# A change to a kernel

A Trainium2 kernel in raw Bass. Each change is traced through the code before it is run; then its result is given, and at the end why.

## The inputs

From the reference program:

~~~python
kernel_name = 'mk_macaron_d1_jaxref_r8_f735e7'
_drawn_inputs = setup_inputs
def setup_inputs(seed: int=0):
    np.random.seed(seed)
    _w = jnp.asarray
    def _L0_attn_setup():
        import jax, jax.numpy as jnp
        import numpy as np
        D_MODEL = 128
        N_HEADS = 16
        D_HEAD = D_MODEL // N_HEADS
        EPS = 1e-06
        B, N = (1, 256)
        def _phi(x):
            return jax.nn.elu(x) + 1.0
        def _split_heads(y, b, n):
            return y.reshape(b, n, N_HEADS, D_HEAD).transpose(0, 2, 1, 3)
        key = jax.random.key(seed)
        ks = jax.random.split(key, 10)
        s = 1.0 / np.sqrt(D_MODEL)
        return {'x': jax.random.normal(ks[0], (B, N, D_MODEL), dtype=jnp.float32), 'mask': jnp.tril(jnp.ones((N, N), dtype=bool)), 'Wq': jax.random.normal(ks[1], (D_MODEL, D_MODEL), dtype=jnp.float32) * s, 'bq': jax.random.normal(ks[2], (D_MODEL,), dtype=jnp.float32) * s, 'Wk': jax.random.normal(ks[3], (D_MODEL, D_MODEL), dtype=jnp.float32) * s, 'bk': jax.random.normal(ks[4], (D_MODEL,), dtype=jnp.float32) * s, 'Wv': jax.random.normal(ks[5], (D_MODEL, D_MODEL), dtype=jnp.float32) * s, 'bv': jax.random.normal(ks[6], (D_MODEL,), dtype=jnp.float32) * s, 'Wo': jax.random.normal(ks[7], (D_MODEL, D_MODEL), dtype=jnp.float32) * s, 'bo': jax.random.normal(ks[8], (D_MODEL,), dtype=jnp.float32) * s}
    _L0_attn_in = _L0_attn_setup()
    def _L0_ffn_setup():
        import jax, jax.numpy as jnp
        import numpy as np
        NUM_EXPERTS = 8
        TOP_K = 2
        B, S, D, DF = (4, 256, 128, 512)
        key = jax.random.key(seed)
        ks = jax.random.split(key, 5)
        scale_in = 1.0 / np.sqrt(D)
        scale_ff = 1.0 / np.sqrt(DF)
        return {'x': jax.random.normal(ks[0], (B, S, D), dtype=jnp.float32), 'Wg': jax.random.normal(ks[1], (D, NUM_EXPERTS), dtype=jnp.float32) * scale_in, 'W1': jax.random.normal(ks[2], (NUM_EXPERTS, D, DF), dtype=jnp.float32) * scale_in, 'b1': jnp.zeros((NUM_EXPERTS, DF), dtype=jnp.float32), 'W2': jax.random.normal(ks[3], (NUM_EXPERTS, DF, D), dtype=jnp.float32) * scale_ff, 'b2': jnp.zeros((NUM_EXPERTS, D), dtype=jnp.float32)}
    _L0_ffn_in = _L0_ffn_setup()
    _d = {'L0_attn_x': _L0_attn_in['x'], 'L0_attn_mask': _L0_attn_in['mask'], 'L0_attn_Wq': _L0_attn_in['Wq'], 'L0_attn_bq': _L0_attn_in['bq'], 'L0_attn_Wk': _L0_attn_in['Wk'], 'L0_attn_bk': _L0_attn_in['bk'], 'L0_attn_Wv': _L0_attn_in['Wv'], 'L0_attn_bv': _L0_attn_in['bv'], 'L0_attn_Wo': _L0_attn_in['Wo'], 'L0_attn_bo': _L0_attn_in['bo'], 'L0_ffn_Wg': _L0_ffn_in['Wg'], 'L0_ffn_W1': _L0_ffn_in['W1'], 'L0_ffn_b1': _L0_ffn_in['b1'], 'L0_ffn_W2': _L0_ffn_in['W2'], 'L0_ffn_b2': _L0_ffn_in['b2']}
    _x0 = _d['L0_attn_x']
    _d['L0_attn_x'] = jax.random.normal(jax.random.fold_in(jax.random.key(seed), 1), (1, 2048, 128), dtype=_x0.dtype)
    del _x0
    return _d
def setup_inputs(seed=0):
    import zlib
    import numpy as np
    out = dict(_drawn_inputs(seed))
    spreads = {'L0_ffn_b1': (0.0, 0.1), 'L0_ffn_b2': (0.0, 0.1)}
    factors = {'L0_attn_bq': 22.089, 'L0_attn_bk': 26.072, 'L0_attn_Wq': 3.116}
    for name, (base, spread) in spreads.items():
        noise = np.random.default_rng([zlib.crc32(name.encode()), seed]).standard_normal(out[name].shape)
        drawn = base * np.exp(spread * noise) if base else spread * noise
        out[name] = jnp.asarray(drawn.astype(out[name].dtype))
    for name, factor in factors.items():
        out[name] = (out[name] * factor).astype(out[name].dtype)
    return out
~~~

## The kernel

This version passes the check below. Parts that the changes do not touch are left out, as marked.

~~~python
from contextlib import ExitStack
import concourse.bass as bass
from concourse import mybir
F32 = mybir.dt.float32
F32R = mybir.dt.float32r
BF16 = mybir.dt.bfloat16
I32 = mybir.dt.int32
U32 = mybir.dt.uint32
ALU = mybir.AluOpType
ACT = mybir.ActivationFunctionType
AX = mybir.AxisListType
P = 128
RING = 3
def at_least(eng, sem, value):
    if isinstance(value, int) and value <= 0:
        return
    eng.wait_ge(sem, value)
def macaron_kernel(nc, x_d, Wa, ba, Wg, W1b, W2, b2, out_d):
    T, D = x_d.shape[1], x_d.shape[2]
    E, DF = W2.shape[0], W2.shape[1]
    H, DH = 16, D // 16
    NT = T // P
    FC = DF // P
    TOPK = 2
    NS = (TOPK * T + E * (P - 1)) // P
    QD = 3 * D
    VE = DH + 1
    LN_EPS, ATT_EPS = 1e-5, 1e-6
    CH = 4
    WARM_COUNTS, WARM_HOTS, WARM_INVERSE, WARM_EXPERTS, WARM_ATTENTION, WARM_PROJECT = 8, 4, 4, 8, 9, 4
    NC = NT // CH
    KT = TOPK * NT
    HOTS = ((0, 8), (8, 16), (16, 20))
    ACT_Q, POOL_Q = 20, 30
    assert D == P and NS % RING == 0 and T & (T - 1) == 0
    with ExitStack() as ctx:
        def sb(name, shape, dt=F32):
            return ctx.enter_context(nc.sbuf_tensor(name, shape, dt))
        def sem(name):
            return ctx.enter_context(nc.semaphore(name))
        banks = ctx.enter_context(nc.psum_tensor("banks", [P, 8, 512], F32))
# ... lines 42 to 48 left out
        before = sb("before", [P, E, E])
        head_mask = sb("head_mask", [P, VE, H])
        slot_no = sb("slot_no", [P, NS])
        lane_no = sb("lane_no", [P, P], BF16)
# ... lines 53 to 116 left out
        hi_hot = sb("hi_hot", [P, TOPK * NT, NS], BF16)
        hi_val = sb("hi_val", [P, TOPK * NT, 2, NS], BF16)
        back = sb("back", [P, 2 * NS])
        row_f = sb("row_f", [P, NS])
        empty = sb("empty", [P, NS])
        dst_row = sb("dst_row", [P, NS], I32)
        src_row = sb("src_row", [P, NS], I32)
        top = sb("top", [P, TOPK, NT])
        gap = sb("gap", [P, NT])
        gap_exp = sb("gap_exp", [P, NT])
        gap_den = sb("gap_den", [P, NT])
        half_w = sb("half_w", [P, TOPK, NT])
        xg = sb("xg", [P, RING, P])
        xgT = sb("xgT", [P, RING, P])
        h_pre = sb("h_pre", [P, RING, DF])
        h_act = sb("h_act", [P, RING, DF])
        y_tile = sb("y_tile", [P, RING, P])
        y_back = sb("y_back", [P, TOPK, NT, P])
        xa = sb("xa", [P, 2, P])
        xaT = sb("xaT", [P, 2, P])
        neg = sb("neg", [P, 2, 2 * P])
        expo = sb("expo", [P, 2, 2 * P])
        qk = sb("qk", [P, 2, 2 * P])
        vx = sb("vx", [P, 2, VE, H])
        qT = sb("qT", [P, 2, P])
        kv = sb("kv", [P, 2, DH, P])
        state = sb("state", [P, H * VE])
        prod = sb("prod", [P, VE * P])
        local = sb("local", [P, VE, H])
        nd = sb("nd", [P, VE, H])
        den = sb("den", [P, H])
        rden = sb("rden", [P, H])
        merged = sb("merged", [P, 2, P])
        mT = sb("mT", [P, 2, P])
        xn_rows = [nc.dram_tensor(f"xn_rows{f}", [T, D], F32).ap() for f in range(2)]
        y_rows = [nc.dram_tensor(f"y_rows{f}", [TOPK * T + NS * P, D], F32).ap() for f in range(2)]
        x_in = [sem(f"x_in{c}") for c in range(NC)]
        wg_in, w2_in, b2_in, attn_in = map(sem, ("wg_in", "w2_in", "b2_in", "attn_in"))
        w1b_in = [sem(f"w1b_in{r}") for r in range(RING)]
        experts_ready, expert_w_ready = sem("experts_ready"), sem("expert_w_ready")
        b2_blk_ready, w_all_ready, w_allT_ps, w_allT_sb = map(
            sem, ("b2_blk_ready", "w_all_ready", "w_allT_ps", "w_allT_sb"))
        b2_ps, b2_added, x_mid = sem("b2_ps"), sem("b2_added"), sem("x_mid")
        const_step, consts, blank_ready = sem("const_step"), sem("consts"), sem("blank_ready")
        center_ready, fold_ps, fold_sb, bo_added = map(sem, ("center_ready", "fold_ps", "fold_sb", "bo_added"))
        shift_step = sem("shift_step")
        dve_step = sem("dve_step")
        var_ready, std_ready, shift_ready = sem("var_ready"), sem("std_ready"), sem("shift_ready")
        xn_ready, xn_stored = sem("xn_ready"), sem("xn_stored")
        xnT_ps, xnT_sb, logits_ps = sem("xnT_ps"), sem("xnT_sb"), sem("logits_ps")
        chosen_ready, counts_ps, before_ps = sem("chosen_ready"), sem("counts_ps"), sem("before_ps")
        stats_ready = sem("stats_ready")
        att_var, att_rstd, ln3_root, ln3_step, ln3_ready = map(
            sem, ("att_var", "att_rstd", "ln3_root", "ln3_step", "ln3_ready"))
        hi_ready, pair_ready = sem("hi_ready"), sem("pair_ready")
        x_first, inter_ps = sem("x_first"), sem("inter_ps")
        hot_ready, back_ps, table_ready = sem("hot_ready"), sem("back_ps"), sem("table_ready")
        lo_ready, off_ready, act_hot_ready = sem("lo_ready"), sem("off_ready"), sem("act_hot_ready")
        gap_ready, gap_exp_ready = sem("gap_ready"), sem("gap_exp_ready")
        gathered = [sem(f"gathered{r}") for r in range(RING)]
        scattered = [sem(f"scattered{r}") for r in range(RING)]
        xg_ps, xg_sb, h_ps, h_biased, h_gelu = map(sem, ("xg_ps", "xg_sb", "h_ps", "h_biased", "h_gelu"))
        y_ps, y_sb = map(sem, ("y_ps", "y_sb"))
        y_loaded = [[sem(f"y_loaded{k}_{c}") for c in range(NC)] for k in range(TOPK)]
        xa_sb, xa_ps, xaT_sb, qkv_ps = map(sem, ("xa_sb", "xa_ps", "xaT_sb", "qkv_ps"))
        neg_sb, exp_sb, v_sb, phi_sb = map(sem, ("neg_sb", "exp_sb", "v_sb", "phi_sb"))
        qT_ps, qT_sb, kv_sb, prefix_ps = map(sem, ("qT_ps", "qT_sb", "kv_sb", "prefix_ps"))
        state_ps, state_sb = map(sem, ("state_ps", "state_sb"))
        prod_sb, local_sb, nd_sb, den_sb, rden_sb = map(sem, ("prod_sb", "local_sb", "nd_sb", "den_sb", "rden_sb"))
        merged_sb, m_ps, mT_sb, proj_ps, x_attn = map(sem, ("merged_sb", "m_ps", "mT_sb", "proj_ps", "x_attn"))
        x_final, out_stored = sem("x_final"), sem("out_stored")
        spare_ready = sem("spare_ready")
        xg_bank = banks[:, 0, 0:P]
        def y_bank(r): return banks[:, 5 + r, 0:P]
        def h_bank(r): return banks[:, 2 + r, :]
        w_allT_bank = banks[:, 1, 0:P]
        def xnT_bank(c): return banks[:, 2 + c, :]
        PARTS = (((0, NT // 2), (NT // 2, NT)), ((0, NT - 2), (NT - 2, NT)))
        def logit_bank(f, k):
            bank, first = (((6, 0), (0, 0)), ((3, H * VE), (0, 0)))[f][k]
            return banks[:, bank, first:first + NT * E]
        def parts_done(f, k):
            return len(PARTS[0]) * f + k + 1
        before_bank = banks[:, 7, 0:NT * E]
        count_bank = banks[:, 1, 0:E]
        back_bank = banks[:, 0, 0:2 * NS]
        prefix_bank = banks[:, 0:3, 0:VE // 3 * P]
        qkv_bank = banks[:, 4, 0:QD]
        xa_bank, qT_bank, xn_bank = banks[:, 5, 0:P], banks[:, 5, P:2 * P], banks[:, 4, QD:QD + P]
        def xn_tail_bank(t): return banks[:, (1, 2, 4, 5)[t % 4], 0:P]
        inter_bank = banks[:, 3, 0:H * VE]
        proj_bank, m_bank = banks[:, 6, 0:P], banks[:, 6, P:2 * P]
        state_bank = banks[:, 7, 0:H * VE]
        def slots(eng, body):
            for r in range(RING):
                body(r, r)
            with eng.Fori(1, NS // RING - 1) as j:
                for r in range(RING):
                    body(j * RING + r, r)
            for r in range(RING):
                body(NS - RING + r, r)
# ... lines 218 to 243 left out
                def stage(i, r):
                    e = sp.value_load(expert_i[0:1, bass.ds(i, 1)], min_val=0, max_val=E - 1)
                    at_least(sp, h_ps, base + i - RING + 1)
                    at_least(sp, h_biased, base + i - RING + 1)
                    sp.dma_start(w1b[:, r, :], W1b[bass.ds(e, 1), :, :].rearrange("a p n -> (a p) n")).then_inc(w1b_in[r], 16)
# ... lines 249 to 262 left out
        def _(pool):
# ... lines 264 to 267 left out
            g.memset(before[:, :, :], 1.0).then_inc(const_step, 1)
            g.memset(head_mask[:, :, :], 1.0).then_inc(const_step, 1)
            pool.wait_ge(const_step, 5)
            g.affine_select(out=ident[:, :], in_=ident[:, :], compare_op=ALU.not_equal, fill=1.0, base=0,
                            pattern=[[-1, P]], channel_multiplier=1).then_inc(consts, 1)
# ... lines 273 to 284 left out
            g.affine_select(out=tri[:, :], in_=tri[:, :], compare_op=ALU.is_ge, fill=0.0, base=0,
                            pattern=[[1, P]], channel_multiplier=-1).then_inc(consts, 1)
            g.affine_select(out=head_mask[:, :, :], in_=head_mask[:, :, :], compare_op=ALU.is_ge, fill=0.0, base=0,
                            pattern=[[0, VE], [-DH, H]], channel_multiplier=1).then_inc(const_step, 1)
            pool.wait_ge(const_step, 6)
            g.affine_select(out=head_mask[:, :, :], in_=head_mask[:, :, :], compare_op=ALU.is_ge, fill=0.0,
                            base=DH - 1, pattern=[[0, VE], [DH, H]], channel_multiplier=-1).then_inc(consts, 1)
            g.memset(tile_mask[:, :], 1.0).then_inc(const_step, 1)
            pool.wait_ge(const_step, 7)
            g.affine_select(out=tile_mask[:, :], in_=tile_mask[:, :], compare_op=ALU.is_ge, fill=0.0, base=0,
                            pattern=[[-E, NT]], channel_multiplier=1).then_inc(const_step, 1)
            pool.wait_ge(const_step, 8)
            g.affine_select(out=tile_mask[:, :], in_=tile_mask[:, :], compare_op=ALU.is_ge, fill=0.0, base=E - 1,
                            pattern=[[E, NT]], channel_multiplier=-1).then_inc(const_step, 1)
# ... lines 299 to 304 left out
            g.memset(center[:, :], -1.0 / D).then_inc(const_step, 1)
            pool.wait_ge(const_step, 15)
            g.affine_select(out=center[:, :], in_=center[:, :], compare_op=ALU.not_equal, fill=1.0 - 1.0 / D, base=0,
                            pattern=[[-1, P]], channel_multiplier=1).then_inc(center_ready, 1)
            g.memset(vx[:, :, :, :], 1.0).then_inc(consts, 1)
            g.memset(state[:, :], 0.0).then_inc(consts, 1)
            pool.wait_ge(b2_in, 16 * NT)
            g.tensor_tensor(b2_blk[:, :, :], b2_rep[:, :].unsqueeze(1).to_broadcast([P, NT, P]),
                            tile_mask[:, :].unsqueeze(2).to_broadcast([P, NT, P]), ALU.mult).then_inc(b2_blk_ready, 1)
            def ffn_moves(f):
                for a in range(0, KT, KT // 4):
                    pool.wait_ge(hi_ready, 2 * f + 2 * a // KT + 1)
                    b = a + KT // 4
                    g.tensor_tensor(hi_val[:, a:b, 1, :], hi_hot[:, a:b, :],
                                    pair_no[:, a:b].unsqueeze(2).to_broadcast([P, KT // 4, NS]), ALU.mult).then_inc(pair_ready, 1)
                for q in range(POOL_Q, KT):
                    g.tensor_scalar(lo_hot[:, q, :], lane_no[:, :], lo_f[:, q:q + 1], None,
                                    ALU.is_equal).then_inc(pair_ready, 1)
                pool.wait_ge(xn_stored, 16 * NC * (f + 1))
                pool.wait_ge(table_ready, f + 1)
                lag = 7
                for n in range(NS + lag):
                    if n < NS:
                        at_least(pool, xg_ps, NS * f + n - RING + 1)
                        g.indirect_dma_start(
                            out=xg[:, n % RING, :], out_offset=None, in_=xn_rows[f][:, :],
# ... lines 331 to 333 left out
                    if i >= 0:
                        pool.wait_ge(y_sb, NS * f + i + 1)
                        g.indirect_dma_start(
                            out=y_rows[f][:, :],
# ... lines 338 to 340 left out
            def reciprocal_root(k, a, b):
                pool.wait_ge(att_var, k + 1)
                g.tensor_tensor(rstd[:, a:b], var[:, a:b], minus_half[:, a:b], ALU.pow).then_inc(att_rstd, 1)
            ffn_moves(0)
            reciprocal_root(0, 0, CH)
            def outer(i):
                r = i % 2
                pool.wait_ge(phi_sb, i + 1)
                pool.wait_ge(v_sb, i + 1)
                at_least(pool, prefix_ps, i - 1)
                k4 = qk[:, r, P:2 * P].rearrange("p (h d) -> p h d", h=H).unsqueeze(1).to_broadcast([P, DH, H, DH])
                v4 = vx[:, r, 0:DH, :].unsqueeze(3).to_broadcast([P, DH, H, DH])
                o4 = kv[:, r, :, :].rearrange("p e (h d) -> p e h d", h=H)
                g.tensor_tensor(o4, k4, v4, ALU.mult).then_inc(kv_sb, 1)
            def ln3_moments(b):
                t = b * CH
                pool.wait_ge(stats_ready, NT + t + CH)
                at_least(pool, ln3_ready, b)
                st = stats[:, t:t + CH, :]
                g.tensor_tensor(halves_3[:, :, :], st[:, :, 1:3], st[:, :, 4:6], ALU.add).then_inc(ln3_step, 1)
                g.tensor_tensor(apart_3[:, :], st[:, :, 1], st[:, :, 4], ALU.subtract).then_inc(ln3_step, 1)
                pool.wait_ge(ln3_step, b * 7 + 2)
                g.tensor_tensor(halves_3[:, :, :], halves_3[:, :, :], halves_scale[:, :, :], ALU.mult).then_inc(ln3_step, 1)
                g.tensor_tensor(apart_quarter_3[:, :], apart_3[:, :], quarter[:, :], ALU.mult).then_inc(ln3_step, 1)
                pool.wait_ge(ln3_step, b * 7 + 4)
                g.tensor_tensor(apart_3[:, :], apart_3[:, :], apart_quarter_3[:, :], ALU.mult).then_inc(ln3_step, 1)
                g.tensor_tensor(var_3[:, :], halves_3[:, :, 1], eps[:, :], ALU.add).then_inc(ln3_step, 1)
                pool.wait_ge(ln3_step, b * 7 + 6)
                g.tensor_tensor(var_3[:, :], var_3[:, :], apart_3[:, :], ALU.add).then_inc(ln3_step, 1)
            def ln3_roots(b):
                t = b * CH
                pool.wait_ge(ln3_step, b * 7 + 7)
                g.tensor_tensor(rstd_3[:, t:t + CH], var_3[:, :], minus_half[:, 0:CH], ALU.pow).then_inc(ln3_root, 1)
                pool.wait_ge(ln3_root, b + 1)
                g.tensor_tensor(shift_3[:, t:t + CH], halves_3[:, :, 0], rstd_3[:, t:t + CH], ALU.mult).then_inc(ln3_ready, 1)
            def add_bo(j):
                pool.wait_ge(xa_sb, 2 * j + 2)
                x2 = x[:, 2 * j:2 * j + 2, :]
                g.tensor_tensor(x2, x2, w_fold[:, QD:].unsqueeze(1).to_broadcast([P, 2, P]), ALU.add).then_inc(bo_added, 1)
            for i in range(NT):
                outer(i)
                if i == 0:
                    reciprocal_root(1, CH, NT)
                    pool.wait_ge(fold_sb, 2)
                if i % 2 == 0:
                    add_bo(i // 2)
                if i > CH and i % CH == 3:
                    ln3_moments(i // CH - 1)
                if i > 2 * CH and i % CH == 1:
                    ln3_roots(i // CH - 2)
            ln3_roots(NC - 2)
            ln3_moments(NC - 1)
            ln3_roots(NC - 1)
            ffn_moves(1)
        @block.scalar
        def _(act):
            s = nc.scalar
            def ffn(f):
                if f == 0:
                    for half in range(2):
                        act.wait_ge(var_ready, half + 1)
                        cols = slice(half * NT // 2, (half + 1) * NT // 2)
                        s.activation(std[:, cols], var[:, cols], ACT.Sqrt).then_inc(std_ready, 1)
                        for c in range(half * NC // 2, (half + 1) * NC // 2):
                            act.wait_ge(xnT_ps, c + 1)
                            s.copy(xnT[:, c * CH * P:(c + 1) * CH * P], xnT_bank(c)).then_inc(xnT_sb, 1)
                if f == 0:
                    act.wait_ge(fold_ps, 1)
                    s.copy(wg_mid[:, :], banks[:, 1, 0:E]).then_inc(fold_sb, 1)
                    s.copy(w_fold[:, :], banks[:, 7, :]).then_inc(fold_sb, 1)
                act.wait_ge(lo_ready, f + 1)
                for q in range(ACT_Q, POOL_Q):
                    ins = s.activation(off[:, q - ACT_Q, :], lane_no[:, :], ACT.Square, scale=-1.0,
                                       bias=lo_f[:, q:q + 1])
                ins.then_inc(off_ready, 1)
                act.wait_ge(off_ready, f + 1)
                s.activation(lo_hot[:, ACT_Q:POOL_Q, :], off[:, :, :], ACT.Relu, scale=-1.0,
                             bias=tri[:, P - 1:P]).then_inc(act_hot_ready, 1)
# ... lines 419 to 423 left out
                def rows(i, r):
                    act.wait_ge(xg_ps, base + i + 1)
                    at_least(act, h_ps, base + i - RING + 1)
                    s.copy(xgT[:, r, :], xg_bank).then_inc(xg_sb, 1)
                def step(i, r, lead=True):
                    if lead:
                        rows(i + 2, (r + 2) % RING)
                    act.wait_ge(h_biased, base + i + 1)
                    at_least(act, y_ps, base + i - RING + 1)
                    s.activation(h_act[:, r, :], h_pre[:, r, :], ACT.Gelu_apprx_tanh).then_inc(h_gelu, 1)
# ... lines 434 to 444 left out
                act.wait_ge(w_allT_ps, f + 1)
                s.copy(w_allT[:, :], w_allT_bank).then_inc(w_allT_sb, 1)
            ffn(0)
            def norm_3(t):
                act.wait_ge(ln3_ready, t // CH + 1)
                s.activation(xn[:, t, :], x[:, t, :], ACT.Identity,
                             bias=shift_3[:, t:t + 1], scale=rstd_3[:, t:t + 1]).then_inc(xn_ready, 1)
            def turned_3(t, bank):
                act.wait_ge(xnT_ps, NC + t + 1)
                s.copy(xnT[:, (t % 2) * P:(t % 2 + 1) * P], bank).then_inc(xnT_sb, 1)
            def norm(i):
                if i == CH:
                    act.wait_ge(shift_ready, 2)
                at_least(act, xa_ps, i - 1)
                s.activation(xa[:, i % 2, :], x[:, i, :], ACT.Identity,
                             bias=shift[:, i:i + 1], scale=rstd[:, i:i + 1]).then_inc(xa_sb, 1)
            def pre(i):
                r = i % 2
                act.wait_ge(xa_ps, i + 1)
                at_least(act, qkv_ps, i - 1)
                s.copy(xaT[:, r, :], xa_bank).then_inc(xaT_sb, 1)
                act.wait_ge(qkv_ps, i + 1)
                at_least(act, exp_sb, i - 1)
                s.activation(neg[:, r, :], qkv_bank[:, 0:2 * P], ACT.Relu, scale=-1.0).then_inc(neg_sb, 1)
                at_least(act, kv_sb, i - 1)
                at_least(act, state_ps, i - 1)
                s.copy(vx[:, r, 0:DH, :], qkv_bank[:, 2 * P:QD].rearrange("p (h d) -> p d h", h=H)).then_inc(v_sb, 1)
                if i >= 4:
                    turned_3(i - 4, xn_bank)
                act.wait_ge(neg_sb, i + 1)
                at_least(act, phi_sb, i - 1)
                s.activation(expo[:, r, :], neg[:, r, :], ACT.Exp, scale=-1.0).then_inc(exp_sb, 1)
            def post(i):
                act.wait_ge(m_ps, i + 1)
                at_least(act, proj_ps, i - 1)
                s.copy(mT[:, i % 2, :], m_bank).then_inc(mT_sb, 1)
            act.wait_ge(consts, 14)
            act.wait_ge(shift_ready, 1)
            norm(0)
            norm(1)
            pre(0)
            pre(1)
            norm(2)
            NORM_LAG = 2 * CH + 3
            for i in range(NT):
                act.wait_ge(qT_ps, i + 1)
                at_least(act, inter_ps, i - 1)
                s.copy(qT[:, i % 2, :], qT_bank).then_inc(qT_sb, 1)
                if i:
                    post(i - 1)
                if i + 2 < NT:
                    pre(i + 2)
                else:
                    turned_3(i - 2, xn_bank)
                if i + 3 < NT:
                    norm(i + 3)
                if i >= NORM_LAG:
                    norm_3(i - NORM_LAG)
            post(NT - 1)
            for t in range(NT - 2, NT):
                turned_3(t, xn_tail_bank(t))
            for t in range(NT - NORM_LAG, NT):
                norm_3(t)
            ffn(1)
        @block.vector
        def _(dve):
            v = nc.vector
            steps = [0]
            def link(ins):
                steps[0] += 1
                ins.then_inc(dve_step, 1)
                dve.wait_ge(dve_step, steps[0])
            def variance(a, b, done):
                me, mo = stats[:, a:b, 1], stats[:, a:b, 4]
                v.tensor_tensor(m_sum[:, a:b], me, mo, ALU.add).then_inc(dve_step, 1)
                v.tensor_tensor(v_sum[:, a:b], stats[:, a:b, 2], stats[:, a:b, 5], ALU.add).then_inc(dve_step, 1)
                steps[0] += 2
                link(v.tensor_tensor(m_dif[:, a:b], me, mo, ALU.subtract))
                v.tensor_scalar(mean[:, a:b], m_sum[:, a:b], 0.5, None, ALU.mult).then_inc(dve_step, 1)
                steps[0] += 1
                link(v.scalar_tensor_tensor(out=v_dif[:, a:b], in0=m_dif[:, a:b], scalar=0.25, in1=m_dif[:, a:b],
                                            op0=ALU.mult, op1=ALU.mult))
                link(v.scalar_tensor_tensor(out=v_dif[:, a:b], in0=v_sum[:, a:b], scalar=1.0 / D, in1=v_dif[:, a:b],
                                            op0=ALU.mult, op1=ALU.add))
                v.tensor_scalar(var[:, a:b], v_dif[:, a:b], LN_EPS, None, ALU.add).then_inc(done, 1)
            def attention_shift(k, a, b):
                dve.wait_ge(att_rstd, k + 1)
                v.scalar_tensor_tensor(out=shift[:, a:b], in0=mean[:, a:b], scalar=-1.0, in1=rstd[:, a:b],
                                       op0=ALU.mult, op1=ALU.mult).then_inc(shift_step, 1)
                dve.wait_ge(shift_step, k + 1)
                v.tensor_scalar(shift[:, a:b], shift[:, a:b], 1.0, None, ALU.add).then_inc(shift_ready, 1)
            def gate_and_route(f):
# ... lines 537 to 563 left out
                link(v.tensor_tensor(below[:, :, :], before[:, :, :],
                                     tiles_of[:, :].unsqueeze(1).to_broadcast([P, E, E]), ALU.mult))
                link(v.tensor_reduce(first_tile[:, :], below[:, :, :], AX.X, ALU.add))
                v.tensor_tensor(end_tile[:, :], first_tile[:, :], tiles_of[:, :], ALU.add).then_inc(dve_step, 1)
                steps[0] += 1
                link(v.tensor_scalar(first_tile[:, :], first_tile[:, :], float(P), None, ALU.mult))
                dve.wait_ge(before_ps, f + 1)
                link(v.tensor_tensor(slot[:, :, :], before_bank.rearrange("p (t e) -> p t e", e=E),
                                     first_tile[:, :].unsqueeze(1).to_broadcast([P, NT, E]), ALU.add))
                link(v.tensor_tensor(picked[:, :, :, :], is_rank[:, :, :, :],
                                     slot[:, :, :].unsqueeze(1).to_broadcast([P, TOPK, NT, E]), ALU.mult))
                with nc.allow_low_precision(reason="whole numbers below 2 ** 24, summed in float32"):
                    link(v.tensor_reduce(pos_i[:, :], picked[:, :, :, :].rearrange("p k t e -> p (k t) e"),
# ... lines 577 to 590 left out
                v.tensor_scalar(hi_val[:, :, 0, :], hi_hot[:, :, :], own_lane[:, 0:1], None,
                                ALU.mult).then_inc(hot_ready, 1)
                for a, b in HOTS:
                    v.tensor_tensor(lo_hot[:, a:b, :], lane_no[:, :].unsqueeze(1).to_broadcast([P, b - a, P]),
# ... lines 595 to 603 left out
                v.scalar_tensor_tensor(out=empty[:, :], in0=back[:, NS:2 * NS], scalar=0.0, in1=spare_row[:, :],
                                       op0=ALU.is_equal, op1=ALU.mult).then_inc(dve_step, 1)
                steps[0] += 1
                link(v.scalar_tensor_tensor(out=row_f[:, :], in0=back[:, NS:2 * NS], scalar=float(P), in1=back[:, 0:NS],
# ... lines 608 to 610 left out
                v.tensor_scalar(src_row[:, :], dst_row[:, :], T - 1, None, ALU.bitwise_and).then_inc(table_ready, 1)
                v.tensor_scalar(expert_w[:, :], expert_f[:, :], float(E - 1), float(DF), ALU.min, ALU.mult).then_inc(expert_w_ready, 1)
                both = logit[:, :, :].unsqueeze(1).to_broadcast([P, TOPK, NT, E])
                link(v.tensor_tensor(picked[:, :, :, :], is_rank[:, :, :, :], both, ALU.mult))
# ... lines 615 to 617 left out
                else:
                    link(v.tensor_tensor(gap[:, :], top[:, 1, :], top[:, 0, :], ALU.subtract))
                    dve.wait_ge(ln3_ready, NC)
                    v.tensor_tensor(gap[:, :], gap[:, :], rstd_3[:, :], ALU.mult).then_inc(gap_ready, 1)
                dve.wait_ge(gap_exp_ready, f + 1)
                link(v.tensor_scalar(gap_den[:, :], gap_exp[:, :], 1.0, 2.0, ALU.add, ALU.mult))
# ... lines 624 to 628 left out
            def experts(f):
                base = NS * f
                def hidden(i, r):
                    dve.wait_ge(h_ps, base + i + 1)
                    at_least(dve, h_gelu, base + i - RING + 1)
                    v.tensor_tensor(h_pre[:, r, :].rearrange("p (c n) -> p c n", c=FC),
                                    h_bank(r).rearrange("p (c n) -> p c n", c=FC),
                                    w1b[:, r, DF:DF + FC].unsqueeze(2).to_broadcast([P, FC, P]),
                                    ALU.add).then_inc(h_biased, 1)
                def output(j, r):
                    i = j * RING + r
                    dve.wait_ge(y_ps, base + i + 1)
                    at_least(dve, scattered[r], j * 16 + 16 * (NS // RING) * f)
                    v.tensor_copy(y_tile[:, r, :], y_bank(r)).then_inc(y_sb, 1)
                LAG = 2
# ... lines 644 to 653 left out
            def phi(i):
                dve.wait_ge(exp_sb, i + 1)
                at_least(dve, local_sb, i - 1)
                at_least(dve, kv_sb, i - 1)
                at_least(dve, state_ps, i - 1)
                v.scalar_tensor_tensor(out=qk[:, i % 2, :], in0=qkv_bank[:, 0:2 * P], scalar=0.0, in1=expo[:, i % 2, :],
                                       op0=ALU.max, op1=ALU.add).then_inc(phi_sb, 1)
            def combine(f):
# ... lines 662 to 665 left out
                for t in range(NT):
                    if t % CH == 0:
                        dve.wait_ge(y_loaded[0][t // CH], 16 * (f + 1))
                        dve.wait_ge(b2_added, NC * f + t // CH + 1)
                        for u in range(t, t + CH):
                            v.scalar_tensor_tensor(out=x[:, u, :], in0=y_back[:, 0, u, :],
                                                   scalar=half_w[:, 0, u:u + 1], in1=x[:, u, :],
                                                   op0=ALU.mult, op1=ALU.add).then_inc(x_first, 1)
                        dve.wait_ge(y_loaded[1][t // CH], 16 * (f + 1))
                    dve.wait_ge(x_first, NT * f + t + 1)
                    v.scalar_tensor_tensor(out=x[:, t, :], in0=y_back[:, 1, t, :],
                                           scalar=half_w[:, 1, t:t + 1], in1=x[:, t, :],
                                           op0=ALU.mult, op1=ALU.add).then_inc(x_final if f else x_mid, 1)
                    if f == 0 and t:
                        dve.wait_ge(x_mid, t)
# ... lines 681 to 694 left out
            def start_half(half):
# ... lines 696 to 705 left out
                for t in range(a, b):
                    v.tensor_scalar(xn[:, t, :], x[:, t, :], mean[:, t:t + 1], rstd[:, t:t + 1],
                                    ALU.subtract, ALU.mult).then_inc(xn_ready, 1)
            start_half(0)
            start_half(1)
            gate_and_route(0)
            experts(0)
            combine(0)
            def attend(i):
                r = i % 2
                dve.wait_ge(prefix_ps, i + 1)
                at_least(dve, local_sb, i)
                q4 = qk[:, r, 0:P].unsqueeze(1).unsqueeze(1).to_broadcast([P, 3, VE // 3, P])
                v.tensor_tensor(prod[:, :].rearrange("p (b e n) -> p b e n", b=3, n=P),
                                prefix_bank.rearrange("p b (e n) -> p b e n", n=P), q4, ALU.mult).then_inc(prod_sb, 1)
                dve.wait_ge(prod_sb, i + 1)
                at_least(dve, nd_sb, i)
                v.tensor_reduce(local[:, :, :].rearrange("p e h -> p (e h)"),
                                prod[:, :].rearrange("p (g d) -> p g d", d=DH), AX.X, ALU.add).then_inc(local_sb, 1)
                dve.wait_ge(local_sb, i + 1)
                dve.wait_ge(inter_ps, i + 1)
                v.tensor_tensor(nd[:, :, :].rearrange("p e h -> p (e h)"), inter_bank,
                                local[:, :, :].rearrange("p e h -> p (e h)"), ALU.add).then_inc(nd_sb, 1)
                if i:
                    residual(i - 1)
                dve.wait_ge(nd_sb, i + 1)
                v.tensor_scalar(den[:, :], nd[:, DH, :], ATT_EPS, None, ALU.add).then_inc(den_sb, 1)
                dve.wait_ge(state_ps, i + 1)
                v.tensor_tensor(state[:, :], state_bank, head_mask[:, :, :].rearrange("p e h -> p (e h)"),
                                ALU.mult).then_inc(state_sb, 1)
                dve.wait_ge(den_sb, i + 1)
                v.reciprocal(rden[:, :], den[:, :]).then_inc(rden_sb, 1)
                if i:
                    moments(i - 1)
                dve.wait_ge(rden_sb, i + 1)
                at_least(dve, m_ps, i - 1)
                v.tensor_tensor(merged[:, r, :].rearrange("p (h d) -> p d h", h=H), nd[:, 0:DH, :],
                                rden[:, :].unsqueeze(1).to_broadcast([P, DH, H]), ALU.mult).then_inc(merged_sb, 1)
                if i == 0:
                    attention_shift(1, CH, NT)
            def residual(i):
                dve.wait_ge(bo_added, i // 2 + 1)
                dve.wait_ge(proj_ps, i + 1)
                v.tensor_tensor(x[:, i, :], proj_bank, x[:, i, :], ALU.add).then_inc(x_attn, 1)
            def moments(i):
                dve.wait_ge(x_attn, i + 1)
                v.bn_stats(stats[:, i, :], x[:, i, :]).then_inc(stats_ready, 1)
            for i in range(NT):
                if i + 1 < NT:
                    phi(i + 1)
                attend(i)
            gate_and_route(1)
            experts(1)
            combine(1)
        @block.tensor
        def _(pe):
            mm = nc.tensor.matmul
            def keep_warm(n, bank=6):
                for _ in range(n):
                    mm(banks[:, bank, :], blank[:, 0:P], blank[:, :], start=True, stop=True)
            pe.wait_ge(blank_ready, 1)
            pe.wait_ge(consts, 14)
            def gate():
                def turn(c):
                    for t in range(c * CH, (c + 1) * CH):
                        pe.wait_ge(xn_ready, t + 1)
                        last = pe.transpose(xnT_bank(c)[:, (t % CH) * P:(t % CH + 1) * P], xn[:, t, :], ident[:, :])
                    last.then_inc(xnT_ps, 1)
                def logits(c):
                    pe.wait_ge(xnT_sb, c + 1)
                    k, = (k for k, (a, b) in enumerate(PARTS[0]) if a <= c * CH < b)
                    bank = logit_bank(0, k)
                    for t in range(c * CH, (c + 1) * CH):
                        last = mm(bank[:, t * E:(t + 1) * E], xnT[:, t * P:(t + 1) * P], wg[:, :], start=True, stop=True)
                    if (c + 1) * CH == PARTS[0][k][1]:
                        last.then_inc(logits_ps, 1)
# ... lines 782 to 788 left out
                pe.wait_ge(center_ready, 1)
                mm(banks[:, 1, 0:E], center[:, :], wg[:, :], start=True, stop=True)
                mm(banks[:, 7, 0:QD], per_feature[:, :], bias[:, 0:QD], start=True, stop=False)
                mm(banks[:, 7, 0:QD], center[:, :], w_attn[:, 0:QD], start=False, stop=True)
                mm(banks[:, 7, QD:], tri[0:1, :], bias[:, QD:], start=True, stop=True).then_inc(fold_ps, 1)
                pe.wait_ge(fold_sb, 2)
            def route(f):
                for k, (a, b) in enumerate(PARTS[f]):
                    pe.wait_ge(chosen_ready, parts_done(f, k))
                    for t in range(a, b):
                        last = mm(count_bank, ones_bf[:, :], chosen[:, t, :], start=(t == 0), stop=(t == NT - 1))
                    if b == NT:
                        last.then_inc(counts_ps, 1)
                    for t in range(a, min(b, NT - 1)):
                        left = NT - 1 - t
                        mm(before_bank[:, (t + 1) * E:], ones_bf[:, :],
                           chosen[:, t, :].unsqueeze(1).to_broadcast([P, left, E]), start=(t == 0),
                           stop=False, skip_group_check=True)
                mm(before_bank, strict_bf[:, :], chosen[:, :, :].rearrange("p t e -> p (t e)"),
                   start=False, stop=True, skip_group_check=True).then_inc(before_ps, 1)
                keep_warm(WARM_COUNTS)
                pe.wait_ge(hi_ready, 2 * f + 1)
                keep_warm(WARM_HOTS)
                first_pair = (4 + KT - POOL_Q) * f
                for q in range(KT):
# ... lines 814 to 820 left out
                    if q >= POOL_Q:
                        pe.wait_ge(pair_ready, first_pair + 4 + q - POOL_Q + 1)
                    last = mm(back_bank, lo_hot[:, q, :], hi_val[:, q, :, :].rearrange("p a s -> p (a s)"),
                              start=(q == 0), stop=(q == KT - 1))
                last.then_inc(back_ps, 1)
                keep_warm(WARM_INVERSE)
            def experts(f):
# ... lines 828 to 833 left out
                def hidden(j, r, ahead):
                    i = j * RING + r + ahead
                    q = (r + ahead) % RING
                    fills = j + (r + ahead) // RING + 1
                    pe.wait_ge(w1b_in[q], fills * 16 + 16 * (NS // RING) * f)
                    pe.wait_ge(xg_sb, base + i + 1)
                    at_least(pe, h_biased, base + i - RING + 1)
                    for c in range(FC):
                        last = mm(h_bank(q)[:, c * P:(c + 1) * P], w1b[:, q, c * P:(c + 1) * P], xgT[:, q, :],
                                  start=True, stop=True)
                    last.then_inc(h_ps, 1)
                def output(i, r):
                    col = pe.value_load(expert_w[0:1, bass.ds(i, 1)], min_val=0, max_val=(E - 1) * DF)
                    pe.wait_ge(h_gelu, base + i + 1)
                    at_least(pe, y_sb, base + i - RING + 1)
                    for c in range(FC):
                        last = mm(y_bank(r), h_act[:, r, c * P:(c + 1) * P], w2[:, bass.ds(col + c * P, P)],
                                  start=(c == 0), stop=(c == FC - 1))
                    last.then_inc(y_ps, 1)
                def transposed_rows(j, r, ahead):
                    slot_r = (r + ahead) % RING
                    fills = j + (r + ahead) // RING + 1
                    pe.wait_ge(gathered[slot_r], fills * 16 + 16 * (NS // RING) * f)
                    at_least(pe, xg_sb, base + j * RING + r + ahead)
                    pe.transpose(xg_bank, xg[:, slot_r, :], ident[:, :]).then_inc(xg_ps, 1)
                def step(j, r, last=False):
                    i = j * RING + r
                    if not (last and r + 2 >= RING):
                        transposed_rows(j, r, 2)
                    if not (last and r + 1 >= RING):
                        hidden(j, r, 1)
                    if not (isinstance(i, int) and i == 0):
                        output(i - 1, (r - 1) % RING)
# ... lines 867 to 874 left out
                for r in range(RING):
                    step(NS // RING - 1, r, last=True)
                output(NS - 1, (NS - 1) % RING)
                if f == 0:
# ... lines 879 to 883 left out
                for c in range(NC):
                    last = mm(banks[:, 2 + c, :], w_allT[:, :],
                              b2_blk[:, c * CH:(c + 1) * CH, :].rearrange("p t n -> p (t n)"), start=True, stop=True)
                    last.then_inc(b2_ps, 1)
            gate()
# ... lines 889 to 891 left out
            def turn_3(t, bank):
                pe.wait_ge(x_attn, t + 1)
                at_least(pe, xnT_sb, NC + t)
                pe.transpose(bank, x[:, t, :], ident[:, :]).then_inc(xnT_ps, 1)
            def gate_3(t, part=0, done=False):
                pe.wait_ge(xnT_sb, NC + t + 1)
                last = mm(logit_bank(1, part)[:, t * E:(t + 1) * E], xnT[:, (t % 2) * P:(t % 2 + 1) * P], wg_mid[:, :],
                          start=True, stop=True)
                if done:
                    last.then_inc(logits_ps, 1)
            def turn_x(i):
                pe.wait_ge(xa_sb, i + 1)
                at_least(pe, xaT_sb, i)
                at_least(pe, qT_sb, i - 1)
                pe.transpose(xa_bank, xa[:, i % 2, :], ident[:, :]).then_inc(xa_ps, 1)
            def project(i):
                at_least(pe, phi_sb, i)
                at_least(pe, exp_sb, i)
                if i >= 4:
                    turn_3(i - 4, xn_bank)
                pe.wait_ge(xaT_sb, i + 1)
                mm(qkv_bank, xaT[:, i % 2, :], wqkv, start=True, stop=True).then_inc(qkv_ps, 1)
            def turn_m(i):
                pe.wait_ge(merged_sb, i + 1)
                at_least(pe, x_attn, i)
                pe.transpose(m_bank, merged[:, i % 2, :], ident[:, :]).then_inc(m_ps, 1)
            def out_proj(i):
                pe.wait_ge(mT_sb, i + 1)
                mm(proj_bank, mT[:, i % 2, :], w_attn[:, QD:], start=True, stop=True).then_inc(proj_ps, 1)
            def attn(i):
                r = i % 2
                lead = i + 2 < NT
                pe.wait_ge(phi_sb, i + 1)
                pe.wait_ge(xaT_sb, min(i + 2, NT))
                pe.transpose(qT_bank, qk[:, r, 0:P], ident[:, :]).then_inc(qT_ps, 1)
                pe.wait_ge(kv_sb, i + 1)
                at_least(pe, prod_sb, i)
                n = VE // 3
                for b in range(2):
                    mm(prefix_bank[:, b, :], tri[:, :], kv[:, r, b * n:(b + 1) * n, :].rearrange("p e n -> p (e n)"),
                       start=True, stop=True)
                mm(prefix_bank[:, 2, 0:2 * P], tri[:, :], kv[:, r, 2 * n:, :].rearrange("p e n -> p (e n)"),
                   start=True, stop=True)
                mm(prefix_bank[:, 2, 2 * P:], tri[:, :], qk[:, r, P:2 * P], start=True, stop=True).then_inc(prefix_ps, 1)
                if i:
                    turn_m(i - 1)
                if lead:
                    turn_x(i + 2)
                pe.wait_ge(qT_sb, i + 1)
                if i:
                    pe.wait_ge(state_sb, i)
                at_least(pe, nd_sb, i)
                if i >= 3:
                    gate_3(i - 3)
                mm(inter_bank, qT[:, r, :], state[:, :], start=True, stop=True).then_inc(inter_ps, 1)
                if i:
                    out_proj(i - 1)
                if lead:
                    project(i + 2)
                mm(state_bank, qk[:, r, P:2 * P], vx[:, r, :, :].rearrange("p e h -> p (e h)"),
                   start=(i == 0), stop=True, skip_group_check=True).then_inc(state_ps, 1)
                if not lead:
                    pe.wait_ge(phi_sb, NT)
                    turn_3(i - 2, xn_bank)
            pe.wait_ge(x_mid, 1)
            keep_warm(WARM_ATTENTION)
            for i in range(2):
                turn_x(i)
                project(i)
                if i == 0:
                    keep_warm(WARM_PROJECT)
            for i in range(NT):
                attn(i)
            pe.wait_ge(nd_sb, NT)
            gate_3(NT - 3, done=True)
            turn_m(NT - 1)
            turn_3(NT - 2, xn_tail_bank(NT - 2))
            out_proj(NT - 1)
            gate_3(NT - 2, part=1)
            turn_3(NT - 1, xn_tail_bank(NT - 1))
            gate_3(NT - 1, part=1, done=True)
            route(1)
            experts(1)
_INS = ['L0_attn_x', 'W_attn', 'b_attn', 'L0_ffn_Wg', 'W1b', 'L0_ffn_W2', 'L0_ffn_b2']
def kernel(**inputs):
    import numpy as _np
    import concourse.bacc as _bacc
    from concourse import mybir as _mybir
# ... lines 980 to 982 left out
    E, D, DF = W1.shape
# ... lines 984 to 987 left out
    for name in _INS:
        a = _np.ascontiguousarray(inputs[name])
        arrays[f"in_{name}"] = a
        args.append(nc.dram_tensor(f"in_{name}", a.shape, _mybir.dt.from_np(a.dtype), kind="ExternalInput").ap())
    shape = inputs['L0_attn_x'].shape
    out = nc.dram_tensor("out_0", shape, _mybir.dt.float32, kind="ExternalOutput").ap()
# ... lines 994 to 997 left out
~~~

## The check

Each version is built for the chip and then run in the instruction-level simulator with its race detector on. The run must end, and the outputs must be finite and agree with the reference within bounds. A version can fail by a data race, a semaphore race, a deadlock, NaN or inf, wrong values, a read of memory that it has not written, or a refusal by the build. The simulator fills memory that was never written with NaN and refuses most reads of bytes that still belong to an earlier tile.

## Change 1, to the kernel above

~~~diff
--- before.py
+++ after.py
@@ -141,6 +141,7 @@
         qT = sb("qT", [P, 2, P])
         kv = sb("kv", [P, 2, DH, P])
         state = sb("state", [P, H * VE])
+        state_raw = sb("state_raw", [P, H * VE])
         prod = sb("prod", [P, VE * P])
         local = sb("local", [P, VE, H])
         nd = sb("nd", [P, VE, H])
@@ -181,7 +182,7 @@
         xa_sb, xa_ps, xaT_sb, qkv_ps = map(sem, ("xa_sb", "xa_ps", "xaT_sb", "qkv_ps"))
         neg_sb, exp_sb, v_sb, phi_sb = map(sem, ("neg_sb", "exp_sb", "v_sb", "phi_sb"))
         qT_ps, qT_sb, kv_sb, prefix_ps = map(sem, ("qT_ps", "qT_sb", "kv_sb", "prefix_ps"))
-        state_ps, state_sb = map(sem, ("state_ps", "state_sb"))
+        state_ps, state_sb, raw_sb = map(sem, ("state_ps", "state_sb", "raw_sb"))
         prod_sb, local_sb, nd_sb, den_sb, rden_sb = map(sem, ("prod_sb", "local_sb", "nd_sb", "den_sb", "rden_sb"))
         merged_sb, m_ps, mT_sb, proj_ps, x_attn = map(sem, ("merged_sb", "m_ps", "mT_sb", "proj_ps", "x_attn"))
         x_final, out_stored = sem("x_final"), sem("out_stored")
@@ -377,6 +378,11 @@
                 pool.wait_ge(xa_sb, 2 * j + 2)
                 x2 = x[:, 2 * j:2 * j + 2, :]
                 g.tensor_tensor(x2, x2, w_fold[:, QD:].unsqueeze(1).to_broadcast([P, 2, P]), ALU.add).then_inc(bo_added, 1)
+            def own_heads(i):
+                pool.wait_ge(raw_sb, i + 1)
+                pool.wait_ge(inter_ps, i + 1)
+                g.tensor_tensor(state[:, :], state_raw[:, :], head_mask[:, :, :].rearrange("p e h -> p (e h)"),
+                                ALU.mult).then_inc(state_sb, 1)
             for i in range(NT):
                 outer(i)
                 if i == 0:
@@ -388,6 +394,8 @@
                     ln3_moments(i // CH - 1)
                 if i > 2 * CH and i % CH == 1:
                     ln3_roots(i // CH - 2)
+                if 0 < i:
+                    own_heads(i - 1)
             ln3_roots(NC - 2)
             ln3_moments(NC - 1)
             ln3_roots(NC - 1)
@@ -496,6 +504,10 @@
                     pre(i + 2)
                 else:
                     turned_3(i - 2, xn_bank)
+                if i + 1 < NT:
+                    act.wait_ge(state_ps, i + 1)
+                    at_least(act, state_sb, i)
+                    s.copy(state_raw[:, :], state_bank).then_inc(raw_sb, 1)
                 if i + 3 < NT:
                     norm(i + 3)
                 if i >= NORM_LAG:
@@ -730,9 +742,6 @@
                     residual(i - 1)
                 dve.wait_ge(nd_sb, i + 1)
                 v.tensor_scalar(den[:, :], nd[:, DH, :], ATT_EPS, None, ALU.add).then_inc(den_sb, 1)
-                dve.wait_ge(state_ps, i + 1)
-                v.tensor_tensor(state[:, :], state_bank, head_mask[:, :, :].rearrange("p e h -> p (e h)"),
-                                ALU.mult).then_inc(state_sb, 1)
                 dve.wait_ge(den_sb, i + 1)
                 v.reciprocal(rden[:, :], den[:, :]).then_inc(rden_sb, 1)
                 if i:
@@ -948,8 +957,9 @@
                     out_proj(i - 1)
                 if lead:
                     project(i + 2)
-                mm(state_bank, qk[:, r, P:2 * P], vx[:, r, :, :].rearrange("p e h -> p (e h)"),
-                   start=(i == 0), stop=True, skip_group_check=True).then_inc(state_ps, 1)
+                if i + 1 < NT:
+                    mm(state_bank, qk[:, r, P:2 * P], vx[:, r, :, :].rearrange("p e h -> p (e h)"),
+                       start=(i == 0), stop=True, skip_group_check=True).then_inc(state_ps, 1)
                 if not lead:
                     pe.wait_ge(phi_sb, NT)
                     turn_3(i - 2, xn_bank)
~~~

### Trace

1. The hunks in order.
 - New SBUF buffer `state_raw`, [128, 144] float32.
 - New semaphore `raw_sb`.
 - New Pool function `own_heads(i)`: reads `state_raw` and `head_mask`, writes `state`, increments `state_sb`, waits on `raw_sb` and `inter_ps`.
 - Pool loop: `own_heads(i - 1)` at the end of each trip with i > 0.
 - ACT loop: for i + 1 < NT, waits on `state_ps` and `state_sb`, then copies `state_bank` (bank 7, columns 0 to 143) into `state_raw` and increments `raw_sb`.
 - DVE `attend`: the `state_ps` wait and the masked product into `state` are removed.
 - PE `attn`: the state matmul is skipped on the last trip.

2. Legality and space. H * VE = 16 * 9 = 144 elements, so `state_raw` costs 576 bytes per partition; the growth is small. Pool's product reads `state_raw` and `head_mask` and writes `state`, all SBUF. The Trainium skill's PSUM page says GpSimd can never touch PSUM; the new ACT copy brings the bank into SBUF first, and ScalarE may read PSUM. All three shapes are [128, 144]. Nothing here for the build to refuse.

3. Counts, with T = 2048 and NT = 16. ACT copies on i = 0..14, so `raw_sb` ends at 15. Pool trips 1..15 run `own_heads(0)` to `own_heads(14)`; the last needs `raw_sb` 15. `state_sb` ends at 15, and PE's `pe.wait_ge(state_sb, i)` asks for at most 15. `state_ps` ends at 15. The printed waits on it are `state_ps, i - 1` in `phi`, at most 14, the same in `pre`, at most 14, and the new ACT wait, at most 15. Every printed wait is attainable. Left-out parts of `gate_and_route` and `combine` are not judged.

4. Can PE's accumulation overwrite bank 7 while ACT reads it? State matmul i+1 follows PE's `state_sb >= i + 1`, which comes from `own_heads(i)`, which waited `raw_sb >= i + 1`, the completion of ACT copy i. For i = 0: copy 0 gives `raw_sb` 1, Pool gives `state_sb` 1, and only then does attn(1) pass. For the last, copy 14 leads to `state_sb` 15, awaited in attn(15), so `route(1)` writing `before_bank` in bank 7 also comes later. In the opposite direction ACT waits `state_ps >= i + 1`. Both directions are ordered, and no DVE access to bank 7 remains in the attention loop.

5. Is `state_raw` reused too early? Copy i waits `at_least(act, state_sb, i)`, so `own_heads(i-1)` has finished reading. Copy 0 needs no predecessor and writes all 144 columns before Pool's first read, which waits `raw_sb` 1. Closed by those two waits.

6. Is `state` overwritten while the inter matmul reads it? `own_heads(i)` waits `inter_ps >= i + 1`, so inter matmul i has completed. Trip 0 reads the memset zeros, behind PE's `consts` 14. `own_heads(0)` writes after `inter_ps` 1, which also puts it after Pool's own memset of `state` and after the `head_mask` selects, since PE passed `consts` 14 first. The GPSIMD page warns that consecutive Pool instructions are no barrier between cores; here a semaphore chain through PE stands between them.

7. Do the values match? The bank accumulates from `start=(i == 0)`. Inter matmul i uses the masked sum through tile i-1, since `state_sb >= i` means `own_heads(i-1)` ran, and `own_heads(i)` needs `inter_ps` i+1. Neither an older nor a newer state can be seen. The skipped matmul 15 had fed only a state that no later inter matmul reads.

8. Does the removed DVE wait leave anything uncovered? `phi(i+1)` rewrites `qk` slot (i+1)%2, last read by state matmul i-1; it has its own `at_least(dve, state_ps, i - 1)` with its argument i+1, namely i. The rewrite of `vx` in `pre` has the same wait. `den` is followed by the kept `den_sb` wait and `rden` by `rden_sb`. `nd(i)` against the merged product i-1: `inter_ps` i+1 follows `turn_m(i-1)`, which waited `merged_sb` i. None of these leaned on the removed line.

9. Does ACT's new wait make a cycle? Trip 0: ACT copies qT, runs pre(2), then waits `state_ps` 1. PE attn(0) needs `phi_sb` 1, `xaT_sb` 2, `kv_sb` 1, turn_x(2) with `xa_sb` 3 (norm(2), before the loop), `qT_sb` 1, and project(2), whose `phi_sb` 2 comes from phi(1) and whose `xaT_sb` 3 comes from pre(2). All precede the wait. norm(4) in ACT trip 1 needs `shift_ready` 2 from attend(0), which needs Pool's `reciprocal_root(1, CH, NT)` in trip 0, ahead of any `own_heads`.

10. Middle trip i = 7. ACT waits `state_ps` 8 after post(6) and pre(9). PE attn(7) needs `state_sb` 7 from `own_heads(6)`, at the end of Pool trip 7. Before it Pool runs outer(7) (`phi_sb` 8, `v_sb` 8) and `ln3_moments(0)`, needing `stats_ready` 20; moments(3) sits in attend(4), already reachable. `own_heads(6)` needs `raw_sb` 7 (ACT trip 6) and `inter_ps` 7 (attn(6)). turn_x(9) needs norm(9), in ACT trip 6 after copy 6, whose matmul is in attn(6). project(9) then needs pre(9)'s `xaT_sb`, issued before ACT's new wait. All edges point backwards.

11. Tail. PE attn(14) issues its state matmul before `pe.wait_ge(phi_sb, NT)` and turn_3(12). ACT trip 14 runs `turned_3(12, xn_bank)` first, then the copy. phi(15) needs `exp_sb` 16 (pre(15), ACT trip 13) and `state_ps` 14, so turn_3(12) arrives. Its `x_attn` 13 is from attend(13). Copy 14 then gives `raw_sb` 15; Pool trip 15, past `ln3_moments(2)` (`stats_ready` 28, from attend(12)), gives `state_sb` 15. `norm_3(4)` in ACT trip 15 needs `ln3_ready` 2, from `ln3_roots(1)` in Pool trip 13. No wait is left without its increment.

12. Semaphore sharing: `raw_sb` is incremented by ACT alone, `state_sb` now by Pool alone, and `state_ps` by PE alone, each serialised by the chain above. No fault was found. The riskiest new access is ACT's read of bank 7 against PE's next accumulation, closed by `pool.wait_ge(raw_sb, i + 1)` feeding `pe.wait_ge(state_sb, i)`. The forecast is a pass, with the left-out lines as the remaining doubt.

Verdict before the run: it passes the check (chance of passing: 91 in 100).

### Result

The version passed the check. It also gave the right result on a Trainium2 chip.

## Why change 1 passed

A near version was refused by the build:

~~~text
ValueError: I-847 (InstTensorTensor): ins[0], tensor 'banks', is in PSUM, which the Pool engine (nc.gpsimd) cannot read or write, and the compiler refuses it. Issue this instruction on nc.vector or nc.scalar, or give it a tensor in SBUF
  line 998, in kernel: macaron_kernel(nc, *args, out)
  line 262, in macaron_kernel: @block.gpsimd
  line 388, in _: own_heads(i - 1)
  line 383, in own_heads: g.tensor_tensor(state[:, :], state_bank, head_mask[:, :, :].rearrange("p e h -> p (e h)"),
~~~

From that version to this one (the hunks that bear on the fault; 2 others are left out):

~~~diff
--- before.py
+++ after.py
@@ -142,4 +142,5 @@
         kv = sb("kv", [P, 2, DH, P])
         state = sb("state", [P, H * VE])
+        state_raw = sb("state_raw", [P, H * VE])
         prod = sb("prod", [P, VE * P])
         local = sb("local", [P, VE, H])
@@ -182,5 +183,5 @@
         neg_sb, exp_sb, v_sb, phi_sb = map(sem, ("neg_sb", "exp_sb", "v_sb", "phi_sb"))
         qT_ps, qT_sb, kv_sb, prefix_ps = map(sem, ("qT_ps", "qT_sb", "kv_sb", "prefix_ps"))
-        state_ps, state_sb = map(sem, ("state_ps", "state_sb"))
+        state_ps, state_sb, raw_sb = map(sem, ("state_ps", "state_sb", "raw_sb"))
         prod_sb, local_sb, nd_sb, den_sb, rden_sb = map(sem, ("prod_sb", "local_sb", "nd_sb", "den_sb", "rden_sb"))
         merged_sb, m_ps, mT_sb, proj_ps, x_attn = map(sem, ("merged_sb", "m_ps", "mT_sb", "proj_ps", "x_attn"))
@@ -379,12 +380,10 @@
                 g.tensor_tensor(x2, x2, w_fold[:, QD:].unsqueeze(1).to_broadcast([P, 2, P]), ALU.add).then_inc(bo_added, 1)
             def own_heads(i):
-                pool.wait_ge(state_ps, i + 1)
+                pool.wait_ge(raw_sb, i + 1)
                 pool.wait_ge(inter_ps, i + 1)
-                g.tensor_tensor(state[:, :], state_bank, head_mask[:, :, :].rearrange("p e h -> p (e h)"),
+                g.tensor_tensor(state[:, :], state_raw[:, :], head_mask[:, :, :].rearrange("p e h -> p (e h)"),
                                 ALU.mult).then_inc(state_sb, 1)
             for i in range(NT):
                 outer(i)
-                if i:
-                    own_heads(i - 1)
                 if i == 0:
                     reciprocal_root(1, CH, NT)
@@ -504,4 +505,8 @@
                 else:
                     turned_3(i - 2, xn_bank)
+                if i + 1 < NT:
+                    act.wait_ge(state_ps, i + 1)
+                    at_least(act, state_sb, i)
+                    s.copy(state_raw[:, :], state_bank).then_inc(raw_sb, 1)
                 if i + 3 < NT:
                     norm(i + 3)
~~~

The result holds because the masked product, now on Pool, never touches PSUM. `s.copy(state_raw[:, :], state_bank).then_inc(raw_sb, 1)` on ScalarE carries the accumulated bank into SBUF, and `own_heads` multiplies `state_raw[:, :]` by `head_mask`, both in SBUF. The near version put `state_bank` straight into `g.tensor_tensor`, and the build refused that operand: "tensor 'banks', is in PSUM, which the Pool engine (nc.gpsimd) cannot read or write". The rule stands in the message and in the Trainium skill's PSUM page, which says that GpSimd cannot access PSUM. The copy and the changed operand are the differing lines that remove this fault; the first wait of `own_heads` and the place of its call in the loop differ too, but do not bear on it.

The detour must also be ordered. `pool.wait_ge(raw_sb, i + 1)` holds the product until the copy has landed, and `at_least(act, state_sb, i)` holds the next copy until Pool has read the last one. `pool.wait_ge(inter_ps, i + 1)` keeps `state` unchanged until the inter matmul has read it. Since `own_heads(i)` alone increments `state_sb`, PE's `pe.wait_ge(state_sb, i)` also means that the copy out of bank 7 is finished before the next matmul accumulates there. The refused version shows nothing about these waits; the passing run covers them.

The trace in hindsight. The forecast was right. Step 2 decided it: Pool's operands are in SBUF and ScalarE makes the PSUM read. Steps 4 to 6 close the reuse of bank 7, `state_raw` and `state`. The recounts agree: 144 elements are 576 bytes, the three semaphores end at 15, `ln3_moments(0)` needs `stats_ready` 20 and `ln3_moments(2)` needs 28. Step 3 left aside waits inside unprinted parts of `gate_and_route` and `combine`; the simulator pass settles that doubt, and that of a cycle in steps 9 to 11, for the check. The chip run gave the right result.

To carry over. When a product over a PSUM bank moves to Pool, check that another engine first copies the bank to SBUF, and that waits order the copy after the matmul, the product after the copy, the next matmul into the bank after the copy, and the next copy into the same SBUF buffer after the product.
